# A change to a kernel

A Trainium2 kernel in raw Bass. Each change is traced through the code before it is run; then its result is given, and at the end why.

## The inputs

The reference program's inputs, by name, type and shape:

~~~text
L0_attn_x: float32 [4, 512, 256]
L0_attn_wq_codes: float32 [256, 2048]
L0_attn_wq_scales: float32 [8, 2048]
L0_attn_bq: float32 [2048]
L0_attn_wk_codes: float32 [256, 2048]
L0_attn_wk_scales: float32 [8, 2048]
L0_attn_bk: float32 [2048]
L0_attn_wv_codes: float32 [256, 2048]
L0_attn_wv_scales: float32 [8, 2048]
L0_attn_bv: float32 [2048]
L0_attn_wo_codes: float32 [2048, 256]
L0_attn_wo_scales: float32 [64, 256]
L0_attn_bo: float32 [256]
L0_ffn_router_w: float32 [64, 256]
L0_ffn_router_bias: float32 [64]
L0_ffn_gate_w: float32 [64, 64, 256]
L0_ffn_up_w: float32 [64, 64, 256]
L0_ffn_down_w: float32 [64, 256, 64]
L0_ffn_sh_gate_w: float32 [2, 256, 256]
L0_ffn_sh_up_w: float32 [2, 256, 256]
L0_ffn_sh_down_w: float32 [2, 256, 256]
~~~

## The kernel

This version passes the check below. Parts that the changes do not touch are left out, as marked.

~~~python
from contextlib import ExitStack
import numpy as np
import concourse.bass as bass
from concourse import mybir
F32 = mybir.dt.float32
F32R = mybir.dt.float32r
I32 = mybir.dt.int32
BF16 = mybir.dt.bfloat16
ACT = mybir.ActivationFunctionType
ALU = mybir.AluOpType
X = mybir.AxisListType.X
P = 128
D = 256
DC = D // P
N = 2048
NT = N // P
E = 64
K = 4
F = 64
CAP = 32
SH = 512
SM = SH // P
EPS = 1e-5
CH = 512
NCH = N // CH
EG = 4
NG = E // EG
ROW = D + E
H = 16
B = 4
S = 512
HD = 128
BLK = 32
U = H * B
PAIRS = H // 2
SCALE = 1.0 / float(np.sqrt(np.float32(HD)))
RAWS, XGS, YS, ZS = 5, 4, 3, 4
ZPIECES = 4
RANK = 16384.0
LOW, LOWER = -3.0e38, -3.2e38
def f32(ap):
    return ap.bitcast(F32)
class Chain:
    def __init__(self, eng, sem):
        self.eng, self.sem, self.n = eng, sem, 0
    def did(self, ins):
        self.n += 1
        ins.then_inc(self.sem, 1)
    def wait(self):
        self.eng.wait_ge(self.sem, self.n)
class Place:
    def __init__(self, nc, ctx):
        self.nc, self.ctx = nc, ctx
    def keep(self, name, shape, dt=F32):
        return self.ctx.enter_context(self.nc.sbuf_tensor(name, shape, dt))
    def start_map(self, size):
        slab = self.ctx.enter_context(self.nc.sbuf_tensor("map", [P, size // 4], F32))
        self.base = self.nc.sbuf_base - size
        self.end = size
        return slab
    def at(self, offset, name, shape, dt=F32):
        size = int(np.prod(shape[1:])) * (2 if dt == BF16 else 4)
        assert offset + size <= self.end, (name, offset, size, self.end)
        return self.nc.alloc_sbuf_tensor_at(name, shape, dt, offset=self.base + offset)
    def banks(self, names):
        with ExitStack() as ctx:
            return [ctx.enter_context(self.nc.psum_tensor(n, [P, 512], F32)) for n in names]
def pair_of(u):
    return u // (2 * B)
def batch_of(u):
    return (u % (2 * B)) // 2
def head_of(u):
    return 2 * pair_of(u) + u % 2
def mm3(pe, out, lhs, rhs, first, last):
    pe.matmul(out, lhs[0], rhs[0], start=first, stop=False)
    pe.matmul(out, lhs[0], rhs[1], start=False, stop=False)
    return pe.matmul(out, lhs[1], rhs[0], start=False, stop=last)
def macaron_layer(nc, a, out):
    rows = nc.dram_tensor("rows", (N, ROW), F32).ap()
    zrows = [nc.dram_tensor(f"zrows{n}", (K * N + NG * P, D), F32).ap() for n in range(2)]
    with ExitStack() as ctx:
        m = Place(nc, ctx)
        x = m.keep("x", [P, NT, D])
        xT = [m.keep(f"xT{k}", [P, DC, N], F32R) for k in range(2)]
        ident = m.keep("ident", [P, P])
        down_t = m.keep("down_t", [P, N // 2])
        rank_w = m.keep("rank_w", [P, P], BF16)
        selj = m.keep("selj", [E, EG, NG])
        par = m.keep("par", [P, 2])
        dump = m.keep("dump", [P, NG])
        zero = m.keep("zero", [P, 4 * D])
        sel = m.keep("sel", [P, 124])
        mhalf = m.keep("mhalf", [P, 4])
        rbias = m.keep("rbias", [P, E])
        bo = m.keep("bo", [P, D])
        bq = m.keep("bq", [P, H])
        bk = m.keep("bk", [P, H])
        rw = [m.keep(f"rw{k}", [P, DC, E], F32R) for k in range(2)]
# ... lines 99 to 120 left out
        A, Bm, C0, Dm, Em, Fm, SIZE = 0, 16384, 47104, 71680, 97344, 113728, 121920
# ... lines 122 to 127 left out
        raw = [m.at(Bm + 6144 * s, f"raw{s}", [P, 6 * D]) for s in range(RAWS)]
        z = [m.at(Bm + 4096 * s, f"z{s}", [P, 4 * D]) for s in range(ZS)]
        oT = [[m.at(Bm + 16384 + 4096 * s + 2048 * k, f"oT{k}_{s}", [P, S], F32R) for k in range(2)] for s in range(2)]
        axn = m.at(Bm + 24576, "axn", [P, 4, D])
        sil = [m.at(C0 + 2048 * k, f"sil{k}", [P, CH]) for k in range(2)]
        hid = [m.at(C0 + 4096 + 2048 * k, f"hid{k}", [P, CH]) for k in range(2)]
        hT = [m.at(C0 + 8192 + 8192 * k, f"hT{k}", [P, SM, CH], F32R) for k in range(2)]
        prT = [[m.at(C0 + 4096 * s + 2048 * k, f"prT{k}_{s}", [P, S], F32R) for k in range(2)] for s in range(2)]
        v = [[m.at(((Em + 8192), (C0 + 16384))[s] + 4096 * k, f"v{k}_{s}", [P, 4, 2 * HD], F32R) for k in range(2)]
             for s in range(2)]
        pr = [m.at((Em, C0 + 8192)[s], f"pr{s}", [P, 4, S]) for s in range(2)]
        guT = [m.at(Dm + 4096 * s, f"guT{s}", [P, DC, 2 * EG * F]) for s in range(2)]
        dT = [m.at(Dm + 8192 + 2048 * s, f"dT{s}", [P, 2, D]) for s in range(2)]
        keys = m.at(Dm + 4096, "keys", [P, N // 2])
        maskT = m.at(Dm + 10240, "maskT", [P, N // 2], BF16)
        xg = [m.at(Dm + 12288 + 1280 * s, f"xg{s}", [P, ROW]) for s in range(XGS)]
        xgT = [m.at(Dm + 17408 + 1024 * s, f"xgT{s}", [P, DC, P]) for s in range(2)]
        esil = [m.at(Dm + 19456 + 256 * s, f"esil{s}", [P, F]) for s in range(2)]
        ehid = [m.at(Dm + 19968 + 512 * s, f"ehid{s}", [P, 2, F]) for s in range(2)]
        ehT = [m.at(Dm + 20992 + 512 * s, f"ehT{s}", [P, P]) for s in range(2)]
        wtmp = [m.at(Dm + 22016 + 256 * s, f"wtmp{s}", [P, E]) for s in range(2)]
        ws = m.at(Dm + 22528, "ws", [P, NG])
# ... lines 150 to 160 left out
        raw_d = m.at(Bm + 8192, "raw_d", [P, 2, DC, D])
        raw_r = m.at(Bm + 12288, "raw_r", [E, D])
        raw_b = m.at(Bm + 13312, "raw_b", [H, 2, HD])
        rank_f = m.at(Dm, "rank_f", [P, P])
        gate0, gate1, up0, up1, tb0, tb1, rl0, rl1 = m.banks(("gate0", "gate1", "up0", "up1", "tb0", "tb1", "rl0", "rl1"))
        b_s0, b_s1, b_t0, b_t1, b_o, b_out, b_p0, b_p1 = m.banks(("b_s0", "b_s1", "b_t0", "b_t1", "b_o", "b_out", "b_p0",
                                                                  "b_p1"))
        gate, up, tb, rl, b_s, b_t, b_p = ((gate0, gate1), (up0, up1), (tb0, tb1), (rl0, rl1), (b_s0, b_s1), (b_t0, b_t1),
                                           (b_p0, b_p1))
        b_gu, b_d, b_act, b_x, b_h, b_y = gate, up0, up1, tb0, tb1, rl0
        prep_bank = (gate0, gate1, up0, up1)
        ctx.enter_context(nc.psum_tensor("all_banks", [P, 8 * 512], F32))
        names = ("consts p_turned p_hi p_lo veps_ready rstd_ready nmr_ready xn_ready xt_turned hi_done lo_done "
                 "lg_done sh_done exp_done_w masked sum_ready w_ready w_out mask_ready maskT_done maskT_sb kidx_done keys_done "
                 "first_done cand_done top_done tab_done idx_ready gu_done sil_done hid_ready hhi_done hlo_done down_done x_added "
                 "turned sb_gu0 sb_gu1 sb_d sb_x act_done esil_done ehid_done h_turned sb_h y_done y_sb ws_ready x_done stored "
                 "chain aw_in w_mul w_hi aw_ready bo_added s_done nmax_ready exp_done rinv_ready t_done pt_hi pt_lo pv_done q_done "
                 "q_hi q_lo k_done k_hi k_lo v_done v_sum v_hi v_lo o_hi o_lo out_done ax_added in_r in_g in_u in_d in_b in_rb")
        sems = [nc.alloc_semaphore(name=n) for n in names.split()]
        q = dict(zip(names.split(), sems))
        def several(name, count):
            group = [nc.alloc_semaphore(name=f"{name}{s}") for s in range(count)]
            sems.extend(group)
            return group
        x_in, rows_out, raw_in, xg_in = several("x_in", 4), several("rows_out", 4), several("raw_in", RAWS), several("xg_in", XGS)
        z_out, z_in, zeroed, bv_in = several("z_out", YS), several("z_in", ZS), several("zeroed", 2), several("bv_in", 2)
        @ctx.callback
        def _():
            nc.clear_and_free_semaphores(sems)
            nc.all_engine_barrier()
        block = ctx.enter_context(nc.Block())
        CONSTS, JOBS, LOW_JOBS = 13, 8, 7
# ... lines 193 to 197 left out
        def job_out(j):
            if j == 0:
                return [t[:].rearrange("p k e -> p (k e)") for t in rw]
            if j in (1, 2):
                return [t[:, j - 1, :] for t in gw]
            if j in (3, 4):
                return [t[:, j - 3, :] for t in uw]
            return [t[:, 2 * (j - 5):2 * (j - 5) + 2, :].rearrange("p a b -> p (a b)") for t in dw]
        def job_bank(j):
            return prep_bank[j % 4][:, 0:DC * E] if j == 0 else prep_bank[j % 4][:]
        def xn_of(C):
            return axn if 4 <= C < 8 else xn[C % 4]
        def turn_bank(C):
            return tb if C < 4 else b_p
        def chunk_of(C):
            return C if C < 4 else C - 4
        def early(lap):
            return (10, 8)[lap]
        def raw_gu(s, k, which, h):
            return raw[s][:, which * 2 * D + h * D + k * P:which * 2 * D + h * D + (k + 1) * P]
        def raw_down(s, h, k):
            base = 4 * D + k * D + 2 * h * F
            return raw[s][:, base:base + 2 * F]
        @block.tensor
        def _(pe):
            def job(j):
                src, width, sem, n = jobs[j]
                pe.wait_ge(q["consts"], 2)
                pe.wait_ge(q[sem], 16 * n)
                if j >= 4:
                    pe.wait_ge(q["p_lo"], j - 3)
                for i, s in enumerate(src):
                    ins = pe.transpose(prep_bank[j % 4][:, i * width:(i + 1) * width], s, ident[0:width, 0:width])
                ins.then_inc(q["p_turned"], 1)
            def turn(C):
                pe.wait_ge(q["xn_ready"], C + 1)
                if C == 4:
                    pe.wait_ge(q["y_sb"], NG)
                elif C == 5:
                    pe.wait_ge(q["v_sum"], 1)
                    pe.wait_ge(q["k_lo"], 1)
                elif C == 6 or C == 7:
                    pe.wait_ge(q["v_sum"], (4, 6)[C - 6])
                    pe.wait_ge(q["k_lo"], (4, 6)[C - 6])
                elif C == 8:
                    pe.wait_ge(q["v_sum"], U)
                    pe.wait_ge(q["k_lo"], U)
                elif C > 8:
                    pe.wait_ge(q["sh_done"], C - 4)
# ... lines 247 to 288 left out
            def down(c):
# ... lines 290 to 296 left out
                else:
                    pe.wait_ge(q["x_added"], 2 * c)
                if c % NCH >= 2:
                    pe.wait_ge(q["sb_x"], NG * (lap + 1))
# ... lines 301 to 308 left out
            def turn_mask(lap):
                pe.wait_ge(q["mask_ready"], NCH * (lap + 1))
                pe.wait_ge(q["sh_done"], NCH * (lap + 1))
                for i in range(NT // 2):
                    ins = pe.transpose(rl[i // 4][:, (i % 4) * P:(i % 4 + 1) * P],
                                       mask[:, 2 * i:2 * i + 2, :].rearrange("p a e -> p (a e)"), ident[:])
                    if i % 4 == 3:
                        ins.then_inc(q["maskT_done"], 1)
            def rank(lap):
                pe.wait_ge(q["consts"], CONSTS)
                for b in range(2):
                    pe.wait_ge(q["maskT_sb"], 2 * lap + b + 1)
                    pe.matmul(rl[b][:], rank_w[:], maskT[:, b * 512:(b + 1) * 512], start=True, stop=True
                              ).then_inc(q["kidx_done"], 1)
            def candidates(lap):
                pe.wait_ge(q["first_done"], lap + 1)
                for b in range(2):
                    ins = pe.matmul(rl0[0:E, b * CAP:(b + 1) * CAP], ident[:, b * E:(b + 1) * E], first[:],
                                    start=True, stop=True)
                ins.then_inc(q["cand_done"], 1)
            def table(lap):
                pe.wait_ge(q["top_done"], lap + 1)
                for j in range(EG):
                    ins = pe.matmul(rl1[j * CAP:(j + 1) * CAP, 0:NG], top[:], selj[:, j, :], start=True, stop=True)
                ins.then_inc(q["tab_done"], 1)
            def turn_expert(G):
                lap, g, r = G // NG, G % NG, G % RAWS
                if g == 0:
                    pe.wait_ge(q["hid_ready"], 16 * lap + early(lap))
                    pe.wait_ge(q["x_added"], 2 * (NCH * lap + early(lap) // SM))
                    pe.wait_ge(q["idx_ready"], lap + 1)
                pe.wait_ge(raw_in[r], 64 * (G // RAWS + 1))
                pe.wait_ge(q["sb_gu0"], G)
                pe.wait_ge(q["sb_gu1"], G)
                for k in range(DC):
                    for which in range(2):
                        for h in range(2):
                            col = which * EG * F + h * P
                            ins = pe.transpose(b_gu[k][:, col:col + P], raw_gu(r, k, which, h), ident[:])
                    ins.then_inc(q["turned"], 1)
                pe.wait_ge(q["sb_d"], G)
                for h in range(2):
                    for k in range(DC):
                        ins = pe.transpose(b_d[:, h * D + k * P:h * D + (k + 1) * P], raw_down(r, h, k), ident[:])
                ins.then_inc(q["turned"], 1)
                pe.wait_ge(xg_in[G % XGS], 16 * (G // XGS + 1))
                pe.wait_ge(q["sb_x"], G)
                for k in range(DC):
                    ins = pe.transpose(b_x[:, k * P:(k + 1) * P], xg[G % XGS][:, k * P:(k + 1) * P], ident[:])
                ins.then_inc(q["turned"], 1)
            def expert_in(G):
                s = G % 2
                pe.wait_ge(q["sb_gu0"], G + 1)
                pe.wait_ge(q["sb_gu1"], G + 1)
                pe.wait_ge(q["sb_x"], G + 1)
                pe.wait_ge(q["ehid_done"], G)
                for k in range(DC):
                    for e in range(EG):
# ... lines 367 to 370 left out
            def expert_hidden(G):
                pe.wait_ge(q["ehid_done"], G + 1)
                pe.wait_ge(q["sb_h"], G)
                pe.transpose(b_h[:, 0:P], ehid[G % 2][:].rearrange("p h f -> p (h f)"), ident[:]).then_inc(q["h_turned"], 1)
            def expert_out(G):
                s = G % 2
                pe.wait_ge(q["sb_h"], G + 1)
                pe.wait_ge(q["sb_d"], G + 1)
                pe.wait_ge(q["y_sb"], G)
                for h in range(2):
                    ins = pe.matmul(b_y[h * 2 * CAP:(h + 1) * 2 * CAP, 0:D], ehT[s][:, h * 2 * CAP:(h + 1) * 2 * CAP],
                                    dT[s][:, h, :], start=True, stop=True)
                ins.then_inc(q["y_done"], 1)
            def experts(lap):
                turn_expert(NG * lap)
                for g in range(NG):
                    G = NG * lap + g
                    expert_in(G)
                    if g + 1 < NG:
                        turn_expert(G + 1)
                    if g > 0:
                        expert_out(G - 1)
                    expert_hidden(G)
                expert_out(NG * lap + NG - 1)
            def project(bank, n, u):
                b0, h = batch_of(u) * S, u % 2
                for d in range(DC):
                    ins = mm3(pe, bank[:], [t[:, 2 * n + d, h * HD:(h + 1) * HD] for t in w[pair_of(u) % 2]],
                              [t[:, d, b0:b0 + S] for t in xT], d == 0, d == DC - 1)
                return ins
            def queries(u):
# ... lines 402 to 405 left out
                if u > 0:
                    pe.wait_ge(q["v_sum"], u)
                project(b_p0, 0, u).then_inc(q["q_done"], 1)
            def keys_of(u):
                if u > 0:
                    pe.wait_ge(q["k_lo"], u)
                project(b_p1, 1, u).then_inc(q["k_done"], 1)
            def values(n):
                pe.wait_ge(q["q_lo"], n + 1)
                for t in range(2):
                    t0 = batch_of(n) * S + (2 * (n % 2) + t) * P
                    for d in range(DC):
                        ins = mm3(pe, b_p0[:, t * D:(t + 1) * D], [u[:, d, t0:t0 + P] for u in xT],
                                  [u[:, 4 + d, :] for u in w[pair_of(n) % 2]], d == 0, d == DC - 1)
                ins.then_inc(q["v_done"], 1)
            def scores(u, i):
                if u == 0 and i < 2:
# ... lines 423 to 573 left out
        def _(act):
            def job(j):
                act.wait_ge(q["p_turned"], j + 1)
                if j < LOW_JOBS:
                    act.activation(job_out(j)[0], job_bank(j), ACT.Copy).then_inc(q["p_hi"], 1)
                else:
                    act.activation(bq[:], prep_bank[j % 4][:, 0:H], ACT.Copy)
                    act.activation(bk[:], prep_bank[j % 4][:, H:2 * H], ACT.Copy).then_inc(q["p_hi"], 1)
            def zero_out(piece):
                n = K * N // ZPIECES
                act.wait_ge(q["chain"], 1)
                act.dma_start(zrows[0][piece * n:(piece + 1) * n, :].rearrange("(p a r) d -> p a (r d)", p=P, r=4),
                              zero[:].unsqueeze(1).broadcast_to([P, n // P // 4, 4 * D])).then_inc(zeroed[0], 16)
# ... lines 587 to 598 left out
            def high(C):
                for h in range(2):
                    qd = 2 * (C % 4) + h
                    act.wait_ge(q["xt_turned"], 2 * C + h + 1)
                    act.activation(xT[0][:, :, qd * 2 * P:(qd + 1) * 2 * P],
                                   turn_bank(C)[h][:].rearrange("p (c t) -> p c t", c=DC), ACT.Copy).then_inc(q["hi_done"], 1)
            def silu(n):
                act.wait_ge(q["gu_done"], n + 1)
                if n >= 2:
                    act.wait_ge(q["hid_ready"], n - 1)
                act.activation(sil[n % 2][:], gate[n % 2][:], ACT.Silu).then_inc(q["sil_done"], 1)
            def hidden_high(n):
                act.wait_ge(q["hid_ready"], n + 1)
                if n % SM == 0 and n > 0:
                    act.wait_ge(q["down_done"], 2 * (n // SM))
                act.activation(hT[0][:, n % SM, :], hid[n % 2][:], ACT.Copy).then_inc(q["hhi_done"], 1)
            def exp_weights(lap):
                act.wait_ge(q["sh_done"], NCH * (lap + 1))
                act.activation(ex[:], ex[:], ACT.Exp).then_inc(q["exp_done_w"], 1)
            def mask_out(lap):
                for b in range(2):
                    act.wait_ge(q["maskT_done"], 2 * lap + b + 1)
                    act.activation(maskT[:, b * 512:(b + 1) * 512], rl[b][:], ACT.Copy).then_inc(q["maskT_sb"], 1)
            def turned(G):
                s = G % 2
                act.wait_ge(q["turned"], 4 * G + 1)
                if G >= 2:
                    act.wait_ge(q["act_done"], G - 1)
                act.activation(guT[s][:, 0, :], b_gu[0][:], ACT.Copy).then_inc(q["sb_gu0"], 1)
            def gathered(G):
                s = G % 2
                act.wait_ge(q["turned"], 4 * G + 4)
                if G >= 2:
                    act.wait_ge(q["act_done"], G - 1)
                act.activation(xgT[s][:], b_x[:, 0:D].rearrange("p (k t) -> p k t", k=DC), ACT.Copy).then_inc(q["sb_x"], 1)
            def expert_silu(G):
                act.wait_ge(q["act_done"], G + 1)
                if G >= 2:
                    act.wait_ge(q["ehid_done"], G - 1)
                act.activation(esil[G % 2][:], b_act[:, 0:F], ACT.Silu).then_inc(q["esil_done"], 1)
            def expert_hidden(G):
                act.wait_ge(q["h_turned"], G + 1)
                if G >= 2:
                    act.wait_ge(q["y_done"], G - 1)
                act.activation(ehT[G % 2][:], b_h[:, 0:P], ACT.Copy).then_inc(q["sb_h"], 1)
            def expert_out(G):
                act.wait_ge(q["y_done"], G + 1)
                act.wait_ge(q["ws_ready"], G + 1)
                if G >= YS:
                    act.wait_ge(z_out[G % YS], 16 * (G // YS))
                act.activation(y[G % YS][:], b_y[:, 0:D], ACT.Copy, scale=ws[:, G % NG:G % NG + 1]).then_inc(q["y_sb"], 1)
            def experts(lap):
                turned(NG * lap)
                gathered(NG * lap)
                for g in range(NG):
                    G = NG * lap + g
                    if g + 1 < NG:
                        turned(G + 1)
                    expert_silu(G)
                    if g + 1 < NG:
                        gathered(G + 1)
                    if g > 0:
                        expert_out(G - 1)
                    expert_hidden(G)
                expert_out(NG * lap + NG - 1)
            def queries(u):
                act.wait_ge(q["q_done"], u + 1)
                if u >= 2:
                    act.wait_ge(q["s_done"], 4 * (u - 1))
                h = head_of(u)
                act.activation(qT[u % 2][0][:], b_p0[:], ACT.Identity, bias=bq[:, h:h + 1]).then_inc(q["q_hi"], 1)
            def keys_of(u):
                act.wait_ge(q["k_done"], u + 1)
                if u >= 2:
                    act.wait_ge(q["s_done"], 4 * (u - 1))
                h = head_of(u)
                act.activation(kT[u % 2][0][:], b_p1[:], ACT.Identity, bias=bk[:, h:h + 1]).then_inc(q["k_hi"], 1)
            def values(n):
                g, half = n // 2, n % 2
                act.wait_ge(q["v_sum"], n + 1)
                if g >= 2:
                    act.wait_ge(q["pv_done"], 8 * (g - 1))
                act.activation(v[g % 2][0][:, 2 * half:2 * half + 2, :].rearrange("p t f -> p (t f)"),
                               vs[half][:].rearrange("p t f -> p (t f)"), ACT.Copy).then_inc(q["v_hi"], 1)
            def exps(u, i):
                if i == 0 and u >= 2:
                    act.wait_ge(q["t_done"], 4 * (u - 1))
                    act.wait_ge(q["rinv_ready"], u - 1)
                act.wait_ge(q["nmax_ready"], 4 * u + i + 1)
                act.activation(pr[u % 2][:, i, :], b_s[i % 2][:], ACT.Exp, bias=nmax[:, u % 2, i:i + 1], scale=SCALE,
                               accum_out=rsum[:, u % 2, i:i + 1]).then_inc(q["exp_done"], 1)
            def turned_probs(u, kb):
                act.wait_ge(q["t_done"], 4 * u + kb + 1)
                if 4 * u + kb >= 2:
                    act.wait_ge(q["pv_done"], 4 * u + kb - 1)
                act.activation(prT[kb % 2][0][:], b_t[kb % 2][:], ACT.Copy).then_inc(q["pt_hi"], 1)
            def outputs(u):
                act.wait_ge(q["pv_done"], 4 * u + 4)
                if u >= 2:
                    act.wait_ge(q["out_done"], 2 * (u - 1))
                act.activation(oT[u % 2][0][:], b_o[:], ACT.Copy).then_inc(q["o_hi"], 1)
            def piece(n):
                silu(n)
                hidden_high(n)
# ... lines 703 to 801 left out
        def _(dve):
            own = Chain(dve, q["chain"])
            def low_job(j):
                dve.wait_ge(q["p_hi"], j + 1)
                hi, lo = job_out(j)
                dve.tensor_tensor(lo, job_bank(j), f32(hi), ALU.subtract).then_inc(q["p_lo"], 1)
            def statistics(C):
                tiles = range((4 * C) % NT, (4 * C) % NT + 4)
                if C < 4:
                    dve.wait_ge(x_in[C], 16)
                elif C < 8:
                    dve.wait_ge(q["x_added"], 2 * (C - 4) + 2)
                    dve.wait_ge(q["x_done"], 4 * (C - 4) + 4)
                else:
                    dve.wait_ge(q["ax_added"], 2 * (U - 2 * B + 2 * (C - 8) + 2))
                for i in tiles:
                    own.did(dve.bn_stats(stats[:, i, :], x[:, i, :]))
                own.wait()
                for i in tiles:
                    own.did(dve.bn_aggr(mv[:, i, :], stats[:, i, :]))
                own.wait()
                i = tiles[0]
                dve.tensor_scalar(veps[:, i:i + 4], mv[:, i:i + 4, 1], EPS, None, ALU.add).then_inc(q["veps_ready"], 1)
            def shift(C):
                t = slice((4 * C) % NT, (4 * C) % NT + 4)
                dve.wait_ge(q["rstd_ready"], C + 1)
                if C >= 4:
                    dve.wait_ge(q["xn_ready"], C - 3)
                dve.scalar_tensor_tensor(out=nmr[:, t], in0=mv[:, t, 0], scalar=-1.0, in1=rstd[:, t], op0=ALU.mult,
                                         op1=ALU.mult).then_inc(q["nmr_ready"], 1)
            def low(C):
                for h in range(2):
                    qd = 2 * (C % 4) + h
                    dve.wait_ge(q["hi_done"], 2 * C + h + 1)
                    hi, lo = (t[:, :, qd * 2 * P:(qd + 1) * 2 * P] for t in xT)
                    dve.tensor_tensor(lo, turn_bank(C)[h][:].rearrange("p (c t) -> p c t", c=DC), f32(hi), ALU.subtract
                                      ).then_inc(q["lo_done"], 1)
            def pads():
                for s in range(2):
                    own.did(dve.memset(lgb[s][:, :, E:E + 4], LOW))
            def route(C):
                c = chunk_of(C)
                s, t = c % 2, slice((4 * C) % NT, (4 * C) % NT + 4)
                dve.wait_ge(q["lg_done"], c + 1)
                lg = rl[c % 2][:, 0:4 * E].rearrange("p (t e) -> p t e", t=4)
                own.did(dve.tensor_tensor(lgb[s][:, :, 0:E], lg, rbias[:].unsqueeze(1).broadcast_to([P, 4, E]), ALU.add))
                own.did(dve.tensor_reduce(mx[:, t], lg, X, ALU.max))
                own.wait()
                dve.tensor_tensor(ex[:, t, :], lg, mx[:, t].unsqueeze(2).broadcast_to([P, 4, E]), ALU.subtract
                                  ).then_inc(q["sh_done"], 1)
                for i in range(4):
                    own.did(dve.max(best[:, t.start + i, :], lgb[s][:, i, :]))
                own.wait()
                own.did(dve.memset(best[:, t, K:8], LOW))
# ... lines 856 to 861 left out
            def hidden(n):
                dve.wait_ge(q["sil_done"], n + 1)
                if n >= 2:
                    dve.wait_ge(q["hlo_done"], n - 1)
                dve.tensor_tensor(hid[n % 2][:], up[n % 2][:], sil[n % 2][:], ALU.mult).then_inc(q["hid_ready"], 1)
            def add_shared(c):
                if c == 2 * NCH - 1:
                    dve.wait_ge(q["x_done"], 2 * NT)
                for o in range(2):
# ... lines 871 to 873 left out
                    dve.scalar_tensor_tensor(out=xs, in0=tb[o][:], scalar=0.5, in1=xs, op0=ALU.mult, op1=ALU.add
                                             ).then_inc(q["x_added"], 1)
            def sum_weights(lap):
                dve.wait_ge(q["masked"], lap + 1)
                own.did(dve.tensor_reduce(esum[:], ex[:], X, ALU.add))
                own.wait()
                dve.reciprocal(rsum_w[:], esum[:]).then_inc(q["sum_ready"], 1)
            def rank_keys(lap):
                dve.wait_ge(q["consts"], CONSTS)
                for b in range(2):
                    dve.wait_ge(q["kidx_done"], 2 * lap + b + 1)
                    dve.tensor_tensor(keys[:, b * 512:(b + 1) * 512], down_t[:, b * 512:(b + 1) * 512], rl[b][:],
                                      ALU.subtract).then_inc(q["keys_done"], 1)
                dve.wait_ge(q["keys_done"], 2 * lap + 2)
# ... lines 888 to 911 left out
            def indices(lap):
# ... lines 913 to 917 left out
                own.wait()
                dve.tensor_single_scalar(tok_i[:], slot_t[:], 2, ALU.arith_shift_right).then_inc(q["idx_ready"], 1)
            def turned(G):
                s = G % 2
                dve.wait_ge(q["turned"], 4 * G + 2)
                if G >= 2:
                    dve.wait_ge(q["act_done"], G - 1)
                dve.tensor_copy(guT[s][:, 1, :], b_gu[1][:]).then_inc(q["sb_gu1"], 1)
            def turned_down(G):
                s = G % 2
                dve.wait_ge(q["turned"], 4 * G + 3)
                if G >= 2:
                    dve.wait_ge(q["y_done"], G - 1)
                dve.tensor_copy(dT[s][:].rearrange("p h d -> p (h d)"), b_d[:]).then_inc(q["sb_d"], 1)
            def slot_weights(G):
                s, g = G % 2, G % NG
                dve.wait_ge(xg_in[G % XGS], 16 * (G // XGS + 1))
                if G >= 2:
                    dve.wait_ge(q["ws_ready"], G - 1)
                own.did(dve.tensor_tensor(wtmp[s][:], xg[G % XGS][:, D:ROW], sel[:, 60 - EG * g:60 - EG * g + E], ALU.mult))
                own.wait()
                dve.tensor_reduce(ws[:, g:g + 1], wtmp[s][:], X, ALU.add).then_inc(q["ws_ready"], 1)
            def expert_hidden(G):
                s = G % 2
                dve.wait_ge(q["esil_done"], G + 1)
                if G >= 2:
                    dve.wait_ge(q["h_turned"], G - 1)
                for h in range(2):
                    ins = dve.scalar_tensor_tensor(out=ehid[s][:, h, :], in0=b_act[:, F:2 * F], scalar=par[:, h:h + 1],
                                                   in1=esil[s][:], op0=ALU.mult, op1=ALU.mult)
                ins.then_inc(q["ehid_done"], 1)
            def experts(lap):
                turned(NG * lap)
                turned_down(NG * lap)
                slot_weights(NG * lap)
                for g in range(NG):
                    G = NG * lap + g
                    if g + 1 < NG:
                        turned(G + 1)
                    expert_hidden(G)
                    if g + 1 < NG:
                        turned_down(G + 1)
                        slot_weights(G + 1)
            def combine(I):
# ... lines 962 to 966 left out
                own.wait()
                dve.wait_ge(q["x_added"], 2 * (NCH * lap + i // 4 + (0 if I >= 2 * NT - 4 else 1)))
                dve.tensor_tensor(x[:, i, :], x[:, i, :], zi[:, 0:D], ALU.add).then_inc(q["x_done"], 1)
            def queries(u):
                h = head_of(u)
                dve.wait_ge(q["q_hi"], u + 1)
                dve.scalar_tensor_tensor(out=qT[u % 2][1][:], in0=b_p0[:], scalar=bq[:, h:h + 1],
                                         in1=f32(qT[u % 2][0][:]), op0=ALU.add, op1=ALU.subtract).then_inc(q["q_lo"], 1)
            def keys_of(u):
                h = head_of(u)
                dve.wait_ge(q["k_hi"], u + 1)
                dve.scalar_tensor_tensor(out=kT[u % 2][1][:], in0=b_p1[:], scalar=bk[:, h:h + 1],
                                         in1=f32(kT[u % 2][0][:]), op0=ALU.add, op1=ALU.subtract).then_inc(q["k_lo"], 1)
            def values(n):
                dve.wait_ge(q["v_done"], n + 1)
                dve.wait_ge(bv_in[pair_of(n) % 2], 16 * (pair_of(n) // 2 + 1))
                if n >= 2:
                    dve.wait_ge(q["v_lo"], n - 1)
                dve.tensor_tensor(vs[n % 2][:], b_p0[:].rearrange("p (t f) -> p t f", t=2),
                                  bvb[pair_of(n) % 2][:].unsqueeze(1).broadcast_to([P, 2, 2 * HD]), ALU.add
                                  ).then_inc(q["v_sum"], 1)
            def maxima(u, i):
                dve.wait_ge(q["s_done"], 4 * u + i + 1)
                if 4 * u + i >= 2:
                    dve.wait_ge(q["nmax_ready"], 4 * u + i - 1)
                dve.tensor_scalar(junk[i % 2][:], b_s[i % 2][:], -SCALE, None, ALU.mult, ALU.min,
                                  accum_out=nmax[:, u % 2, i:i + 1]).then_inc(q["nmax_ready"], 1)
            def probs(u, i):
                dve.wait_ge(q["pt_hi"], 4 * u + i + 1)
                dve.tensor_tensor(prT[i % 2][1][:], b_t[i % 2][:], f32(prT[i % 2][0][:]), ALU.subtract).then_inc(q["pt_lo"], 1)
            def sums(u):
                if u >= 4:
                    dve.wait_ge(q["ax_added"], 2 * (u - 3))
                dve.reciprocal(rinv[:, u % 4, :], rsum[:, u % 2, :]).then_inc(q["rinv_ready"], 1)
            def outputs(u):
                dve.wait_ge(q["o_hi"], u + 1)
                dve.tensor_tensor(oT[u % 2][1][:], b_o[:], f32(oT[u % 2][0][:]), ALU.subtract).then_inc(q["o_lo"], 1)
            def add(u, o):
                if u < 2 * B:
                    dve.wait_ge(q["bo_added"], batch_of(u) + 1)
                dve.wait_ge(q["out_done"], 2 * u + o + 1)
                for t in range(2):
                    i = 2 * o + t
                    xs = x[:, batch_of(u) * 4 + i, :]
                    ins = dve.scalar_tensor_tensor(out=xs, in0=b_out[:, t * D:(t + 1) * D],
                                                   scalar=rinv[:, u % 4, i:i + 1], in1=xs, op0=ALU.mult, op1=ALU.add)
                ins.then_inc(q["ax_added"], 1)
            own.did(dve.memset(zero[:], 0.0))
            own.did(dve.memset(mhalf[:], -0.5))
            for e in range(EG):
                for h in range(2):
                    own.did(dve.memset(par[e * CAP:(e + 1) * CAP, h:h + 1], 1.0 if e % 2 == h else 0.0))
            own.did(dve.memset(sel[:], 0.0))
            own.wait()
            for e in range(EG):
                own.did(dve.memset(sel[e * CAP:(e + 1) * CAP, 60 + e:61 + e], 0.5))
            pads()
            own.wait()
            dve.wait_ge(q["in_rb"], 32)
            statistics(0)
            low_job(0)
            shift(0)
            statistics(1)
            low_job(1)
            shift(1)
            low_job(2)
            low(0)
            for j in range(3, LOW_JOBS):
# ... lines 1035 to 1208 left out
        def _(pool):
            own = Chain(pool, q["consts"])
            def then(ins):
                own.did(ins)
                own.wait()
            def power(C):
                t = slice((4 * C) % NT, (4 * C) % NT + 4)
                pool.wait_ge(q["veps_ready"], C + 1)
                if C >= 4:
                    pool.wait_ge(q["xn_ready"], C - 3)
                pool.tensor_tensor(rstd[:, t], veps[:, t], mhalf[:], ALU.pow).then_inc(q["rstd_ready"], 1)
            def hidden_low(n):
                pool.wait_ge(q["hhi_done"], n + 1)
                if n % SM == 0 and n > 0:
                    pool.wait_ge(q["down_done"], 2 * (n // SM))
                pool.tensor_tensor(hT[1][:, n % SM, :], hid[n % 2][:], f32(hT[0][:, n % SM, :]), ALU.subtract
                                   ).then_inc(q["hlo_done"], 1)
            def masked(lap):
                pool.wait_ge(q["exp_done_w"], lap + 1)
                pool.wait_ge(q["mask_ready"], NCH * (lap + 1))
                pool.tensor_tensor(ex[:], ex[:], mask[:], ALU.mult).then_inc(q["masked"], 1)
            def weighted(lap):
                pool.wait_ge(q["sum_ready"], lap + 1)
                pool.tensor_tensor(ex[:], ex[:], rsum_w[:].unsqueeze(2).broadcast_to([P, NT, E]), ALU.mult).then_inc(q["w_ready"], 1)
            def gather(G):
                lap, g = G // NG, G % NG
                if g == 0:
                    pool.wait_ge(q["idx_ready"], lap + 1)
                    for s in range(4):
                        pool.wait_ge(rows_out[s], 16 * (lap + 1))
# ... lines 1239 to 1245 left out
            def scatter(G):
                lap, g = G // NG, G % NG
                if g == 0:
                    pool.wait_ge(zeroed[lap], 16 * ZPIECES)
                pool.wait_ge(q["y_sb"], G + 1)
                pool.indirect_dma_start(out=zrows[lap], out_offset=bass.IndirectOffsetOnAxis(ap=slot_i[:, g:g + 1], axis=0),
                                        in_=y[G % YS][:], in_offset=None).then_inc(z_out[G % YS], 16)
            def scale_weights(p, part):
                n = 2 * p + part
                pool.wait_ge(q["aw_in"], 16 * 6 * (n + 1))
                pool.tensor_tensor(raw_c[:], raw_c[:], raw_s[:], ALU.mult).then_inc(q["w_mul"], 1)
            def high_weights(p, part):
                s, n, t = p % 2, 2 * p + part, slice(4 * part, 4 * part + 4)
# ... lines 1259 to 1262 left out
                    pool.wait_ge(q["x_done"], NT)
                else:
                    pool.wait_ge(q["out_done"], 2 * 2 * B * (p - 1))
                pool.tensor_copy(w[s][0][:, t, :], raw_c[:]).then_inc(q["w_hi"], 1)
            def low_weights(p, part):
                s, n, t = p % 2, 2 * p + part, slice(4 * part, 4 * part + 4)
                pool.wait_ge(q["w_hi"], n + 1)
                pool.tensor_tensor(w[s][1][:, t, :], raw_c[:], f32(w[s][0][:, t, :]), ALU.subtract).then_inc(q["aw_ready"], 1)
            def add_bias(b):
                pool.wait_ge(q["in_rb"], 32)
                pool.wait_ge(q["xn_ready"], 4 + b + 1)
                pool.tensor_tensor(x[:, 4 * b:4 * b + 4, :], x[:, 4 * b:4 * b + 4, :], bo[:].unsqueeze(1).broadcast_to([P, 4, D]),
                                   ALU.add).then_inc(q["bo_added"], 1)
            def values(n):
                g, half = n // 2, n % 2
                pool.wait_ge(q["v_hi"], n + 1)
                hi, lo = (t[:, 2 * half:2 * half + 2, :].rearrange("p t f -> p (t f)") for t in v[g % 2])
                pool.tensor_tensor(lo, vs[half][:].rearrange("p t f -> p (t f)"), f32(hi), ALU.subtract).then_inc(q["v_lo"], 1)
            then(pool.memset(ident[:], 0.0))
            then(pool.affine_select(out=ident[:], in_=ident[:], compare_op=ALU.not_equal, fill=1.0,
# ... lines 1283 to 1364 left out
        def _(sp):
            def load(G):
                g, r = G % NG, G % RAWS
                if G >= RAWS:
                    sp.wait_ge(q["turned"], 4 * (G - RAWS) + 3)
                for k, name in enumerate(("gate_w", "up_w")):
                    src = a[name][g * EG:(g + 1) * EG, :, :].rearrange("e f d -> (e f) d").rearrange("(h p) d -> p h d", p=P)
                    sp.dma_start(raw[r][:, k * 2 * D:(k + 1) * 2 * D].rearrange("p (h d) -> p h d", h=2), src
                                 ).then_inc(raw_in[r], 16)
                for k in range(DC):
                    src = a["down_w"][g * EG:(g + 1) * EG, k * P:(k + 1) * P, :].rearrange("e p f -> p e f")
                    sp.dma_start(raw[r][:, 4 * D + k * D:4 * D + (k + 1) * D].rearrange("p (e f) -> p e f", e=EG), src
                                 ).then_inc(raw_in[r], 16)
            def load_x(b):
                sp.dma_start(x[:, 4 * b:4 * b + 4, :], a["x"][b].rearrange("(i p) d -> p i d", p=P)).then_inc(x_in[b], 16)
            def store_rows(C):
                sp.wait_ge(q["xn_ready"], C + 1)
                sp.dma_start(rows.rearrange("(c t p) r -> c p t r", t=4, p=P)[C % 4, :, :, 0:D], xn[C % 4][:]
                             ).then_inc(rows_out[C % 4], 16)
            def store_weights(lap):
                sp.wait_ge(q["w_ready"], lap + 1)
                sp.dma_start(rows.rearrange("(i p) r -> p i r", p=P)[:, :, D:ROW], ex[:]).then_inc(q["w_out"], 16)
            def zero_out(piece):
                n = K * N // ZPIECES
                sp.dma_start(zrows[1][piece * n:(piece + 1) * n, :].rearrange("(p a r) d -> p a (r d)", p=P, r=4),
                             zero[:].unsqueeze(1).broadcast_to([P, n // P // 4, 4 * D])).then_inc(zeroed[1], 16)
            def load_z(I):
                lap, i = I // NT, I % NT
                if i == 0:
                    sp.wait_ge(q["turned"], 4 * NG * (lap + 1))
                    for s in range(YS):
                        sp.wait_ge(z_out[s], 16 * len(range(s, NG * (lap + 1), YS)))
                if I >= ZS:
                    sp.wait_ge(q["x_done"], I - ZS + 1)
# ... lines 1399 to 1408 left out
            def load_qk(p):
                if p > 0:
                    sp.wait_ge(q["aw_ready"], 2 * p)
                projection(p, 0, "wq")
                projection(p, 2, "wk")
# ... lines 1414 to 1423 left out
            def load_bias(p):
                if p > 1:
                    sp.wait_ge(q["v_sum"], 2 * B * (p - 1))
                sp.dma_start(bvb[p % 2][:], a["bv"][p * 2 * HD:(p + 1) * 2 * HD].partition_broadcast(P)
                             ).then_inc(bv_in[p % 2], 16)
            load_x(0)
            sp.dma_start(raw_r[:], a["router_w"]).then_inc(q["in_r"], 16)
            sp.dma_start(rbias[:], a["router_bias"].partition_broadcast(P)).then_inc(q["in_rb"], 16)
            sp.dma_start(raw_g[:], a["sh_gate_w"].rearrange("s (m p) d -> p (s m) d", p=P)).then_inc(q["in_g"], 16)
            load_x(1)
            sp.dma_start(raw_u[:], a["sh_up_w"].rearrange("s (m p) d -> p (s m) d", p=P)).then_inc(q["in_u"], 16)
            for s in range(2):
                sp.dma_start(raw_d[:, s, :, :], a["sh_down_w"][s].rearrange("(c p) f -> p c f", p=P)).then_inc(q["in_d"], 16)
            load_x(2)
            for i, b in enumerate(("bq", "bk")):
                sp.dma_start(raw_b[:, i, :], a[b].rearrange("(h d) -> h d", d=HD)).then_inc(q["in_b"], 16)
            sp.dma_start(bo[:], a["bo"].partition_broadcast(P)).then_inc(q["in_rb"], 16)
            load_x(3)
            for C in range(3):
                store_rows(C)
            sp.wait_ge(q["p_turned"], JOBS)
            load(0)
            load(1)
            store_rows(3)
            for G in range(2, RAWS):
                load(G)
            store_weights(0)
            for s in range(2):
                sp.wait_ge(rows_out[s], 16)
            load_qk(0)
            for G in range(RAWS, 11):
                load(G)
            load_vo(0)
            for G in range(11, NG):
                load(G)
            for I in range(8):
                load_z(I)
# ... lines 1461 to 1469 left out
            for C in (8, 9, 10, 11):
                store_rows(C)
            sp.wait_ge(q["out_done"], 2 * U)
            for G in range(NG, NG + RAWS):
                load(G)
# ... lines 1475 to 1484 left out
            sp.wait_ge(q["x_done"], NT + 12)
            sp.wait_ge(q["x_added"], 2 * (NCH + 3))
            for i in range(8, 12):
                sp.dma_start(view[i, :, :], x[:, i, :]).then_inc(q["stored"], 16)
# ... lines 1489 to 1494 left out
NAMES = [("x", "L0_attn_x")] + [(f"{w}_{t}", f"L0_attn_{w}_{t}") for w in ("wq", "wk", "wv", "wo") for t in ("codes", "scales")] \
# ... lines 1496 to 1498 left out
def kernel(**inputs):
# ... lines 1500 to 1503 left out
    for short, name in NAMES:
        arr = np.ascontiguousarray(inputs[name])
        arrays[f"in_{short}"] = arr
        args[short] = nc.dram_tensor(f"in_{short}", arr.shape, mybir.dt.from_np(arr.dtype), kind="ExternalInput").ap()
    out = nc.dram_tensor("out", (B, S, D), F32, kind="ExternalOutput").ap()
# ... lines 1509 to 1512 left out
~~~

## The check

Each version is built for the chip and then run in the instruction-level simulator with its race detector on. The run must end, and the outputs must be finite and agree with the reference within bounds. A version can fail by a data race, a semaphore race, a deadlock, NaN or inf, wrong values, a read of memory that it has not written, or a refusal by the build. The simulator fills memory that was never written with NaN and refuses most reads of bytes that still belong to an earlier tile.

## Change 1, to the kernel above

~~~diff
--- before.py
+++ after.py
@@ -86,7 +86,6 @@
         down_t = m.keep("down_t", [P, N // 2])
         rank_w = m.keep("rank_w", [P, P], BF16)
         selj = m.keep("selj", [E, EG, NG])
-        par = m.keep("par", [P, 2])
         dump = m.keep("dump", [P, NG])
         zero = m.keep("zero", [P, 4 * D])
         sel = m.keep("sel", [P, 124])
@@ -137,7 +136,7 @@
              for s in range(2)]
         pr = [m.at((Em, C0 + 8192)[s], f"pr{s}", [P, 4, S]) for s in range(2)]
         guT = [m.at(Dm + 4096 * s, f"guT{s}", [P, DC, 2 * EG * F]) for s in range(2)]
-        dT = [m.at(Dm + 8192 + 2048 * s, f"dT{s}", [P, 2, D]) for s in range(2)]
+        dT = [m.at(Dm + 8192 + 2048 * s, f"dT{s}", [P, EG, P]) for s in range(2)]
         keys = m.at(Dm + 4096, "keys", [P, N // 2])
         maskT = m.at(Dm + 10240, "maskT", [P, N // 2], BF16)
         xg = [m.at(Dm + 12288 + 1280 * s, f"xg{s}", [P, ROW]) for s in range(XGS)]
@@ -175,7 +174,7 @@
                  "first_done cand_done top_done tab_done idx_ready gu_done sil_done hid_ready hhi_done hlo_done down_done x_added "
                  "turned sb_gu0 sb_gu1 sb_d sb_x act_done esil_done ehid_done h_turned sb_h y_done y_sb ws_ready x_done stored "
                  "chain aw_in w_mul w_hi aw_ready bo_added s_done nmax_ready exp_done rinv_ready t_done pt_hi pt_lo pv_done q_done "
-                 "q_hi q_lo k_done k_hi k_lo v_done v_sum v_hi v_lo o_hi o_lo out_done ax_added in_r in_g in_u in_d in_b in_rb")
+                 "q_hi q_lo k_done k_hi k_lo v_done v_sum v_hi v_lo o_hi o_lo out_done ax_added in_r in_g in_u in_d in_b in_rb in_bo")
         sems = [nc.alloc_semaphore(name=n) for n in names.split()]
         q = dict(zip(names.split(), sems))
         def several(name, count):
@@ -215,9 +214,8 @@
             return (10, 8)[lap]
         def raw_gu(s, k, which, h):
             return raw[s][:, which * 2 * D + h * D + k * P:which * 2 * D + h * D + (k + 1) * P]
-        def raw_down(s, h, k):
-            base = 4 * D + k * D + 2 * h * F
-            return raw[s][:, base:base + 2 * F]
+        def raw_down(s, e):
+            return raw[s][:, 4 * D + e * P:4 * D + (e + 1) * P]
         @block.tensor
         def _(pe):
             def job(j):
@@ -335,9 +333,8 @@
                 lap, g, r = G // NG, G % NG, G % RAWS
                 if g == 0:
                     pe.wait_ge(q["hid_ready"], 16 * lap + early(lap))
-                    pe.wait_ge(q["x_added"], 2 * (NCH * lap + early(lap) // SM))
-                    pe.wait_ge(q["idx_ready"], lap + 1)
-                pe.wait_ge(raw_in[r], 64 * (G // RAWS + 1))
+                    pe.wait_ge(q["x_added"], 2 * (NCH * lap + 2))
+                pe.wait_ge(raw_in[r], 48 * (G // RAWS + 1))
                 pe.wait_ge(q["sb_gu0"], G)
                 pe.wait_ge(q["sb_gu1"], G)
                 for k in range(DC):
@@ -347,9 +344,8 @@
                             ins = pe.transpose(b_gu[k][:, col:col + P], raw_gu(r, k, which, h), ident[:])
                     ins.then_inc(q["turned"], 1)
                 pe.wait_ge(q["sb_d"], G)
-                for h in range(2):
-                    for k in range(DC):
-                        ins = pe.transpose(b_d[:, h * D + k * P:h * D + (k + 1) * P], raw_down(r, h, k), ident[:])
+                for e in range(EG):
+                    ins = pe.transpose(b_d[:, e * P:(e + 1) * P], raw_down(r, e), ident[:])
                 ins.then_inc(q["turned"], 1)
                 pe.wait_ge(xg_in[G % XGS], 16 * (G // XGS + 1))
                 pe.wait_ge(q["sb_x"], G)
@@ -377,9 +373,11 @@
                 pe.wait_ge(q["sb_h"], G + 1)
                 pe.wait_ge(q["sb_d"], G + 1)
                 pe.wait_ge(q["y_sb"], G)
-                for h in range(2):
-                    ins = pe.matmul(b_y[h * 2 * CAP:(h + 1) * 2 * CAP, 0:D], ehT[s][:, h * 2 * CAP:(h + 1) * 2 * CAP],
-                                    dT[s][:, h, :], start=True, stop=True)
+                for k in range(DC):
+                    for e in range(EG):
+                        ins = pe.matmul(b_y[e * CAP:(e + 1) * CAP, k * P:(k + 1) * P],
+                                        ehT[s][k * F:(k + 1) * F, e * CAP:(e + 1) * CAP], dT[s][k * F:(k + 1) * F, e, :],
+                                        start=True, stop=True)
                 ins.then_inc(q["y_done"], 1)
             def experts(lap):
                 turn_expert(NG * lap)
@@ -646,7 +644,8 @@
                 act.wait_ge(q["ws_ready"], G + 1)
                 if G >= YS:
                     act.wait_ge(z_out[G % YS], 16 * (G // YS))
-                act.activation(y[G % YS][:], b_y[:, 0:D], ACT.Copy, scale=ws[:, G % NG:G % NG + 1]).then_inc(q["y_sb"], 1)
+                act.activation(y[G % YS][:].rearrange("p (d k) -> p k d", k=DC),
+                               b_y[:, 0:D].rearrange("p (k d) -> p k d", k=DC), ACT.Copy, scale=ws[:, G % NG:G % NG + 1]).then_inc(q["y_sb"], 1)
             def experts(lap):
                 turned(NG * lap)
                 gathered(NG * lap)
@@ -843,6 +842,8 @@
                 c = chunk_of(C)
                 s, t = c % 2, slice((4 * C) % NT, (4 * C) % NT + 4)
                 dve.wait_ge(q["lg_done"], c + 1)
+                if C == 0:
+                    dve.wait_ge(q["in_rb"], 16)
                 lg = rl[c % 2][:, 0:4 * E].rearrange("p (t e) -> p t e", t=4)
                 own.did(dve.tensor_tensor(lgb[s][:, :, 0:E], lg, rbias[:].unsqueeze(1).broadcast_to([P, 4, E]), ALU.add))
                 own.did(dve.tensor_reduce(mx[:, t], lg, X, ALU.max))
@@ -928,7 +929,7 @@
                 dve.wait_ge(q["turned"], 4 * G + 3)
                 if G >= 2:
                     dve.wait_ge(q["y_done"], G - 1)
-                dve.tensor_copy(dT[s][:].rearrange("p h d -> p (h d)"), b_d[:]).then_inc(q["sb_d"], 1)
+                dve.tensor_copy(dT[s][:].rearrange("p e d -> p (e d)"), b_d[:]).then_inc(q["sb_d"], 1)
             def slot_weights(G):
                 s, g = G % 2, G % NG
                 dve.wait_ge(xg_in[G % XGS], 16 * (G // XGS + 1))
@@ -942,10 +943,8 @@
                 dve.wait_ge(q["esil_done"], G + 1)
                 if G >= 2:
                     dve.wait_ge(q["h_turned"], G - 1)
-                for h in range(2):
-                    ins = dve.scalar_tensor_tensor(out=ehid[s][:, h, :], in0=b_act[:, F:2 * F], scalar=par[:, h:h + 1],
-                                                   in1=esil[s][:], op0=ALU.mult, op1=ALU.mult)
-                ins.then_inc(q["ehid_done"], 1)
+                dve.tensor_tensor(ehid[s][:], b_act[:, F:2 * F].unsqueeze(1).broadcast_to([P, 2, F]),
+                                  esil[s][:].unsqueeze(1).broadcast_to([P, 2, F]), ALU.mult).then_inc(q["ehid_done"], 1)
             def experts(lap):
                 turned(NG * lap)
                 turned_down(NG * lap)
@@ -1013,16 +1012,12 @@
                 ins.then_inc(q["ax_added"], 1)
             own.did(dve.memset(zero[:], 0.0))
             own.did(dve.memset(mhalf[:], -0.5))
-            for e in range(EG):
-                for h in range(2):
-                    own.did(dve.memset(par[e * CAP:(e + 1) * CAP, h:h + 1], 1.0 if e % 2 == h else 0.0))
             own.did(dve.memset(sel[:], 0.0))
             own.wait()
             for e in range(EG):
                 own.did(dve.memset(sel[e * CAP:(e + 1) * CAP, 60 + e:61 + e], 0.5))
             pads()
             own.wait()
-            dve.wait_ge(q["in_rb"], 32)
             statistics(0)
             low_job(0)
             shift(0)
@@ -1269,7 +1264,7 @@
                 pool.wait_ge(q["w_hi"], n + 1)
                 pool.tensor_tensor(w[s][1][:, t, :], raw_c[:], f32(w[s][0][:, t, :]), ALU.subtract).then_inc(q["aw_ready"], 1)
             def add_bias(b):
-                pool.wait_ge(q["in_rb"], 32)
+                pool.wait_ge(q["in_bo"], 16)
                 pool.wait_ge(q["xn_ready"], 4 + b + 1)
                 pool.tensor_tensor(x[:, 4 * b:4 * b + 4, :], x[:, 4 * b:4 * b + 4, :], bo[:].unsqueeze(1).broadcast_to([P, 4, D]),
                                    ALU.add).then_inc(q["bo_added"], 1)
@@ -1371,10 +1366,8 @@
                     src = a[name][g * EG:(g + 1) * EG, :, :].rearrange("e f d -> (e f) d").rearrange("(h p) d -> p h d", p=P)
                     sp.dma_start(raw[r][:, k * 2 * D:(k + 1) * 2 * D].rearrange("p (h d) -> p h d", h=2), src
                                  ).then_inc(raw_in[r], 16)
-                for k in range(DC):
-                    src = a["down_w"][g * EG:(g + 1) * EG, k * P:(k + 1) * P, :].rearrange("e p f -> p e f")
-                    sp.dma_start(raw[r][:, 4 * D + k * D:4 * D + (k + 1) * D].rearrange("p (e f) -> p e f", e=EG), src
-                                 ).then_inc(raw_in[r], 16)
+                src = a["down_w"][g * EG:(g + 1) * EG, :, :].rearrange("e (p k) f -> p e (k f)", k=DC)
+                sp.dma_start(raw[r][:, 4 * D:6 * D].rearrange("p (e f) -> p e f", e=EG), src).then_inc(raw_in[r], 16)
             def load_x(b):
                 sp.dma_start(x[:, 4 * b:4 * b + 4, :], a["x"][b].rearrange("(i p) d -> p i d", p=P)).then_inc(x_in[b], 16)
             def store_rows(C):
@@ -1437,7 +1430,6 @@
             load_x(2)
             for i, b in enumerate(("bq", "bk")):
                 sp.dma_start(raw_b[:, i, :], a[b].rearrange("(h d) -> h d", d=HD)).then_inc(q["in_b"], 16)
-            sp.dma_start(bo[:], a["bo"].partition_broadcast(P)).then_inc(q["in_rb"], 16)
             load_x(3)
             for C in range(3):
                 store_rows(C)
@@ -1448,6 +1440,7 @@
             for G in range(2, RAWS):
                 load(G)
             store_weights(0)
+            sp.dma_start(bo[:], a["bo"].partition_broadcast(P)).then_inc(q["in_bo"], 16)
             for s in range(2):
                 sp.wait_ge(rows_out[s], 16)
             load_qk(0)
~~~

### Trace

1. Hunks in order.
- `par` [P,2] removed from the kept SBUF tensors.
- `dT` becomes [P, EG, P]: 4·128 = 512 floats, 2048 bytes, as [P,2,256] was.
- New semaphore `in_bo`.
- `raw_down(s, e)` gives 128 columns at 4·D + e·P.
- `turn_expert`: `x_added` threshold changed, `idx_ready` wait removed, `raw_in` 64 → 48, four down transposes re-indexed in `b_d` (up0).
- PE `expert_out`: 2 matmuls become 8, K = 64, M = 32, N = 128, into `b_y` (rl0).
- ACT `expert_out`: output `y` permuted.
- `route`: new `in_rb` wait for C == 0.
- `turned_down`: rearrange names only.
- DVE `expert_hidden`: one broadcast `tensor_tensor` for two masked ops.
- DVE prologue: `par` memsets and the `in_rb` 32 wait removed.
- `add_bias`: waits on `in_bo` 16.
- `load`: one down DMA, three in all; the `bo` DMA moves after `store_weights(0)`.

2. Does anything still use `par`? Its printed reader was `expert_hidden`, now replaced, and its memsets are gone. Slabs use `self.base = self.nc.sbuf_base - size`, so the map shifts with the kept tensors. `own` counts follow `self.n`, so removing 8 memsets lowers later `own.wait()` values by itself. A literal wait on `chain` is ACT's `act.wait_ge(q["chain"], 1)` for `zero`: the first `own.did` is still `memset(zero)`, and the only later increments before it could be met are DVE's own in order. That line stands.

3. Down load. The source for group g is `down_w[4g:4g+4]` of shape [4, 256, 64]; `"e (p k) f -> p e (k f)"` with k=2 gives [128, 4, 128]. Since k and f are adjacent, strides 64 and 1, (k f) merges with p stride 128. The destination `raw[r][:, 1024:1536]` as (p, 4, 128) matches. Partition p, column e·128 + k·64 + f holds down[e, 2p+k, f]. The `raw` tile has 6·256 = 1536 columns, filled by 512 + 512 + 512.

4. `raw_in` count: loads for slot r happen at G = r, r+5, and so on, three DMAs of 16 each, 48 per use. `48 * (G // RAWS + 1)`: G=0 → 48, G=5 → 96, G=31 → 48·7 = 336. Could the count be met by a later load's increments? `load(G)` first waits `turned >= 4*(G-RAWS)+3`, which PE sets after the down transposes of G-5, following its own `raw_in` wait. So a slot has one load in flight. The three DMAs need all 48. Closed.

5. Down transposes: `raw_down(r, e)` [128 p, 128 (k f)] goes to `b_d[:, e*128:(e+1)*128]`, partition k·64+f, column p. Four outputs fill 512 fp32, one bank. `turned` still rises: k=0, k=1, down, x, four per G, so ACT's 4G+1 and 4G+4 and DVE's 4G+2 and 4G+3 hold. `dT[s]` [k·64+f, e, p] = down[e, 2p+k, f]. The copy is 512 to 512 elements with the flattened order e, d.

6. Hidden. `ehid[s]` is [P, 2, F]; input `b_act[:, F:2F]` is [P,64], unsqueezed to [P,1,64] and broadcast to [P,2,64], and `esil` likewise. One tensor input is PSUM (`b_act`) and one is SBUF, so the one-PSUM-input limit holds. Both h copies now carry the full product. PE transposes to `b_h[:, 0:P]`: partition h·64+f, column = slot row. ACT copies into `ehT`. Thus ehT[k·64+f, e·32+c] = hidden of slot (e,c) for both k.
The old masking zeroed rows of the other expert of a pair because K spanned two experts; now each matmul takes one expert alone, so no mask is needed.

7. Matmuls: lhsT = ehT[k·64:(k+1)·64, e·32:(e+1)·32], [64, 32]; rhs = dT[k·64:(k+1)·64, e, :], [64,128]; output `b_y[e*32:(e+1)*32, k*128:(k+1)*128]`, [32,128]. Operand starts 0 and 64 agree between lhs and rhs; output starts 0, 32, 64, 96 are legal column tiles. K=64 is contracted over f, giving y[e,c, 2p+k] at column k·128+p. Sum right.

8. Does `start=True` clear something needed? k=1's matmul into quadrant e clears has_written bits of the whole bank in that quadrant, but not data, and nothing accumulates afterwards. Data of k=0 stays.

9. Row tiles. k=0 uses rows 0–63, k=1 rows 64–127, both writing bank rl0 and the same quadrant e. The Trainium skill's PSUM page says two TensorE writes from different row tiles into one bank × quadrant at once raise a collision, and that software must keep them apart.
Here is the sequence: (k0,e0), (k0,e1), (k0,e2), (k0,e3), (k1,e0), and so on. Between (k0,e0) and (k1,e0) stand three matmuls, in other quadrants. Between (k0,e3) at rows 0–63 and (k1,e0) at rows 64–127 the two target the same bank, different quadrants: 3 and 0. The page quotes AWS that different row tiles may not access the same bank at the same time, yet the measured rule is per quadrant. Same-quadrant pairs are separated by three matmuls on the queue. Does that separation order them on hardware? The TensorE page says a different row group permits concurrency, with starts about 4 ns apart; four column tiles can also be concurrent. So (k0,e0) and (k1,e0) could overlap on silicon. No semaphore stands between them.

10. Whether the check would report that: the check is the instruction-level simulator with a race detector on memory accesses. The printed code already has matmuls of partial rows: `candidates` uses K = 128 and `table` uses `top[:]` with `selj` [E, EG, NG], so K = 64 at rows 0–63 only. Neither has two row tiles in one bank, so no printed precedent settles it. The two writes touch disjoint columns, 0–127 and 128–255, same engine. The TensorE page also says MATMULs start and complete in program order, so no byte is accessed by two writers out of order. A detector keyed to bytes or to engine pairs sees one engine here. This stays a hardware risk and an open, modest check risk.

11. ACT `expert_out`: y[s] rearranged "p (d k) -> p k d" is [P,2,128] with strides 1 and 2; input "p (k d) -> p k d". Output y[2d+k] = b_y[k·128+d], matching 2p+k. Scale is [P,1]. SBUF strided fp32 output is legal. The `y` declaration is omitted; it is indexed `y[G % YS][:]` against `b_y[:, 0:D]` in the old version, so its 2-D shape with D columns follows, and scatter reads it whole.

12. `turn_expert` start at g == 0: old `x_added` threshold: lap 0, early 10 → 10//4 = 2 → 4; new 2·2 = 4. Lap 1: early 8 → 2 → 2·(4+2) = 12; new 12. Identical. Integer match closes it.

13. `idx_ready` wait removed on PE. What did it guard? The first transposes write `b_gu` = gate0/gate1, `b_d` = up0, `b_x` = tb0; `b_h` is tb1, `b_act` up1, `b_y` rl0. `idx_ready` orders DVE's top-k chain, whose PSUM reads are in rl0, rl1. It also covered SBUF `guT`, `dT` overlays on `keys` (Dm+4096..8191) and `maskT` (Dm+10240..12287): `guT[1]` is Dm+4096..8191, overlaying `keys`; `dT[1]` is Dm+10240..12287, overlaying `maskT`; and `rank_f` sits at Dm under guT[0].

14. Is `guT[1]` or `dT[1]` written before the reads of `keys` and `maskT` finish? They are written for G=1. PE reaches `turn_expert(1)` after turn_expert(0), which waits `xg_in[0] >= 16`. The gather has at g == 0 `pool.wait_ge(q["idx_ready"], lap + 1)` before its issue, so `xg_in[0]` cannot reach 16 for lap 0 until `idx_ready` is 1. For lap 1, G=16: `xg_in[0] >= 16*(16//4+1) = 80` counts G=0,4,8,12,16; the fifth needs gather(16), which waits idx_ready 2. So everything past the x transpose stays ordered. At most the gate/up and down transposes of G=0 and G=16 move ahead.

15. Those early parts: PE transposes into gate0, gate1, up0; ACT `turned` writes guT[0] half 0; DVE writes guT[0] half 1 and dT[0]. guT[0] is Dm..Dm+4095, dT[0] Dm+8192..10239. For G=16, s=0 too. What else lives there? `keys` starts Dm+4096; `maskT` Dm+10240. `rank_f` at Dm is a setup buffer; its reader, copying to `rank_w`, is Pool's, counted in `consts`, and rank() waits CONSTS on PE before its matmuls. In program order on DVE, `rank_keys` waits CONSTS before `turned(0)` if the experts follow the top-k, as DVE is in-order. ACT `turned(0)` could come earlier: ACT runs `mask_out` before, but waits on `maskT_done`. Pool's setup is long past: ordering needs a path. PE's `rank(lap)` waits `consts` CONSTS and sits in PE program order, needed for first_done, candidates and table; `turn_expert(0)` follows `table(0)` if the PE order is rank, candidates, table, experts. The main PE sequence is not printed, but `table` writes rl1 that precedes the index, so the order is plausible rather than proved. Other overlays in lines 150–160 are unseen in address.

16. Bank readers: gate0/gate1/up0 previous users are gate_up results; `hid_ready >= 10` (lap 0) covers gate and up of n up to 9, and PE's next shared-expert pieces 10.. are issued after the experts or before? early(0) = 10 says ten pieces precede. Those waits remain, as does `x_added`, for tb. Closed without `idx_ready`.

17. Deadlock: DVE `turned(0)` comes after its indices; ACT `turned(0)` waits `turned` 1. Removing a wait adds no cycle. In `rl0`, `b_y` is written after `sb_h`, which is past xg_in, past idx_ready. Closed.

18. Bias semaphores. `in_rb` is now incremented by only rbias, total 16; `route(0)` waits 16 before the read, and DVE order covers later routes. `add_bias` waits `in_bo` 16. The `bo` DMA is issued on SP after `store_weights(0)`, which waits `w_ready` 1; `add_bias(b)` waits `xn_ready` 5+, after the experts. Does w_ready 1 depend on `bo`? The DVE wait for 32 is gone, so no. `bo` is kept SBUF, unshared. Any unseen `in_rb` 32 wait would hang, but both printed users changed. `in_bo` is in `names`, so it is allocated and cleared.

19. `statistics(0)` no longer waits in_rb; it waits x_in. Nothing else there used rbias. `ehT` columns and `h_turned` guards unchanged; `dT` reuse waits `y_done` G-1, set by the last of the 8 matmuls, which finish in order.

20. Forecast: the arithmetic, counts and shapes all close. The riskiest access is the early write to guT[0]/dT[0] without `idx_ready`, closed for `keys` and `maskT` by the offsets Dm+4096 and Dm+10240, and for everything later by gather's `idx_ready` wait through `xg_in`. Remaining doubt is scratch in omitted lines and the two row tiles in `b_y`. A pass is the likelier end.

Verdict before the run: it passes the check (chance of passing: 75 in 100).

### Result

The version failed with a data race.

~~~text
PsumBankConflict: PSUM bank conflict (core 0): PE WRITE(rl0) and the earlier PE WRITE(rl0) both use PSUM bank 6, partitions 0-31, and nothing orders them: the earlier instruction is PE instruction #448 and engine PE is only synchronized with PE instructions through #425. PSUM collision: two Tensor Engine matmuls from different row tiles (stationary operands at SBUF partitions 0 and 64, tiling mode 64x32) write the same PSUM bank quadrant (partitions 0-31 and 0-31) without ordering. The PE array runs different row tiles of one tiling mode concurrently; on trn2 this is NRT error 1004 (PSUM_COLLISION) at 4 or more fp32 columns per matmul and silently wrong sums at 1-2 columns.
Prior Instruction I-680 :  PE Matmult wait:S[y_sb]>=0 out=[dt.float32@rl0_set:[[512, 32], [1, 128]]] in=[dt.float32@dT0_91_set:[[512, 64], [1, 128]], dt.float32@ehT0_105_set:[[128, 64], [1, 32]]] start_tensor_calc=True stop_tensor_calc=True tile_size=(64, 32) tile_position=(0, 0) 
Current Instruction I-684 :  PE Matmult out=[dt.float32@rl0_set+128:[[512, 32], [1, 128]]] in=[dt.float32@dT0_91_set+32768:[[512, 64], [1, 128]], dt.float32@ehT0_105_set+8192:[[128, 64], [1, 32]]] start_tensor_calc=True stop_tensor_calc=True tile_size=(64, 32) tile_position=(64, 0) 
~~~

## Trying a fix

Step 9 found it: I-680 and I-684 are its k=0 and k=1 matmuls of e=0, at rows 0 and 64, in rl0 partitions 0-31. PE is synchronized only through #425, before #448. A completion wait between the k halves can supply the missing order.

~~~diff
--- before.py
+++ after.py
@@ -175,5 +175,6 @@
                  "turned sb_gu0 sb_gu1 sb_d sb_x act_done esil_done ehid_done h_turned sb_h y_done y_sb ws_ready x_done stored "
                  "chain aw_in w_mul w_hi aw_ready bo_added s_done nmax_ready exp_done rinv_ready t_done pt_hi pt_lo pv_done q_done "
-                 "q_hi q_lo k_done k_hi k_lo v_done v_sum v_hi v_lo o_hi o_lo out_done ax_added in_r in_g in_u in_d in_b in_rb in_bo")
+                 "q_hi q_lo k_done k_hi k_lo v_done v_sum v_hi v_lo o_hi o_lo out_done ax_added in_r in_g in_u in_d in_b in_rb in_bo "
+                 "y_half")
         sems = [nc.alloc_semaphore(name=n) for n in names.split()]
         q = dict(zip(names.split(), sems))
@@ -379,4 +380,7 @@
                                         ehT[s][k * F:(k + 1) * F, e * CAP:(e + 1) * CAP], dT[s][k * F:(k + 1) * F, e, :],
                                         start=True, stop=True)
+                    if k == 0:
+                        ins.then_inc(q["y_half"], 1)
+                        pe.wait_ge(q["y_half"], G + 1)
                 ins.then_inc(q["y_done"], 1)
             def experts(lap):
~~~

The fourth k=0 matmul raises `y_half` once per G, and matmuls complete in order, so the wait for G + 1 covers all four before any k=1 write. The next G is held by `y_sb`. The wait counts an earlier PE increment, so it adds no deadlock, and one more semaphore should fit. The remaining risk is a fault the stop at G = 0 hid, likely in lap 1 or in scratch on left-out lines; a pass is likelier. Chance of passing: 84 in 100.

The patched version passed the check.

The pass confirms that waiting for the k=0 half in `b_y` removes the reported conflict, and that no second fault lay behind it for this check, though the patched version was not run on a chip. The patch cures the fault: `y_half` adds a real order between the two halves. It gives up their overlap and keeps the rest of the change. Putting one half in another bank, likely `rl1`, should also do, though it rests on left-out lines for who else uses that bank.

## Why change 1 failed

The rule stands on the Trainium skill's PSUM page: matmuls from different row tiles of one tiling mode must not write one bank × quadrant at once, and software has to order them. Disjoint columns do not exempt them.

Before the change each `expert_out` matmul took `ehT` and `dT` over all 128 partitions. There was one row tile, so two row tiles could not meet in `b_y`.

A chip would be harmed too: the page measured error 1004 at four or more columns.

The trace in hindsight. Step 9 found the exact pair and the right rule, including that no semaphore stands between them. Step 10 then set it aside: "A detector keyed to bytes or to engine pairs sees one engine here." How the detector is keyed was assumed. The PSUM page names TensorE against TensorE across row tiles as a collision.

Step 10 also leaned on the statement that "MATMULs start and complete in program order". That order does not stop two row tiles from streaming together; step 9 had already given starts about 4 ns apart. The slices `k * F:(k + 1) * F` and the single bank behind `b_y` were enough to forecast the failure.

Step 8's finding on `start=True` settles flags only, not concurrency. Step 20 left the row tiles as a remaining doubt and ranked the `guT[0]`/`dT[0]` writes above them. The patched version passed without restoring the removed `idx_ready` wait.

To carry over. When matmuls of one tiling mode take operands that start at different SBUF partitions (0 and 64 here), check that the row tiles write different PSUM banks or quadrants, or that a wait or an explicit drain orders them; disjoint columns and one engine's queue order are not enough.
